# A change to a kernel

A Trainium2 kernel in Tile for eight cores. Each change is traced through the code before it is run; then its result is given, and at the end why.

## The reference

~~~python
import numpy as np
import jax
import jax.numpy as jnp
def _softmax(x, axis=-1):
    return jax.nn.softmax(x, axis=axis)
def _gelu(x):
    return jax.nn.gelu(x, approximate=True)
def _silu(x):
    return jax.nn.silu(x)
def _sigmoid(x):
    return jax.nn.sigmoid(x)
def _layernorm(x, axis=-1, eps=1e-5):
    m = jnp.mean(x, axis=axis, keepdims=True)
    v = jnp.var(x, axis=axis, keepdims=True)
    return (x - m) / jnp.sqrt(v + eps)
def _scatter_add(tgt, idx, src, axis=0):
    return tgt.at[idx].add(src)
def _segment_sum(src, seg, n):
    return jax.ops.segment_sum(src, seg, n)
kernel_name = 'mk_conv_seq_d1_conv_nhwc512_d904c1'
def setup_float32(seed: int = 0):
    np.random.seed(seed)
    _w = jnp.asarray
    def _rec_inputs():
        import jax
        import jax.numpy as jnp
        _gk = jax.random.key(0)
        x = 7.22e-05 + 1 * jax.random.normal(jax.random.fold_in(_gk, 1), (16, 32, 32, 512), jnp.float32)
        return x
    x = _rec_inputs()
    def _L0_conv_setup():
        import jax, jax.numpy as jnp
        import numpy as np
        N_HEADS = 8
        GROUPS = 32
        EPS = 1e-06
        def _group_norm(x, scale, bias):
            B, T, C = x.shape
            xg = x.reshape(B, T, GROUPS, C // GROUPS)
            mean = xg.mean(axis=(1, 3), keepdims=True)
            var = xg.var(axis=(1, 3), keepdims=True)
            xg = (xg - mean) * jax.lax.rsqrt(var + EPS)
            return xg.reshape(B, T, C) * scale + bias
        def _qkv_attention(qkv):
            bs, length, width = qkv.shape
            ch = width // (3 * N_HEADS)
            q, k, v = jnp.split(qkv, 3, axis=-1)
            scale = 1.0 / np.sqrt(np.sqrt(ch))
            q = (q * scale).reshape(bs * N_HEADS, length, ch)
            k = (k * scale).reshape(bs * N_HEADS, length, ch)
            v = v.reshape(bs * N_HEADS, length, ch)
            weight = jnp.einsum('btc,bsc->bts', q, k)
            weight = jax.nn.softmax(weight.astype(jnp.float32), axis=-1).astype(qkv.dtype)
            a = jnp.einsum('bts,bsc->btc', weight, v)
            return a.reshape(bs, length, -1)
        key = jax.random.key(0)
        ks = jax.random.split(key, 4)
        B, H, W, C = (16, 32, 32, 512)
        x = jax.random.normal(ks[0], (B, H, W, C), dtype=jnp.float32)
        norm_scale = jnp.ones((C,), dtype=jnp.float32)
        norm_bias = jnp.zeros((C,), dtype=jnp.float32)
        qkv_w = jax.random.normal(ks[1], (C, 3 * C), dtype=jnp.float32) / np.sqrt(C)
        qkv_b = jax.random.normal(ks[2], (3 * C,), dtype=jnp.float32) * 0.02
        proj_w = jax.random.normal(ks[3], (C, C), dtype=jnp.float32) / np.sqrt(C)
        proj_b = jnp.zeros((C,), dtype=jnp.float32)
        return {'x': x, 'norm_scale': norm_scale, 'norm_bias': norm_bias, 'qkv_w': qkv_w, 'qkv_b': qkv_b, 'proj_w': proj_w, 'proj_b': proj_b}
    _L0_conv_all = _L0_conv_setup()
    _L0_conv_in = {k: v for k, v in _L0_conv_all.items() if k in ('norm_scale', 'norm_bias', 'qkv_w', 'qkv_b', 'proj_w', 'proj_b', )}
    del _L0_conv_all
    return {
        "x": x,
        "L0_conv_norm_scale": _L0_conv_in["norm_scale"],
        "L0_conv_norm_bias": _L0_conv_in["norm_bias"],
        "L0_conv_qkv_w": _L0_conv_in["qkv_w"],
        "L0_conv_qkv_b": _L0_conv_in["qkv_b"],
        "L0_conv_proj_w": _L0_conv_in["proj_w"],
        "L0_conv_proj_b": _L0_conv_in["proj_b"],
    }
def reference_float32(x, L0_conv_norm_scale, L0_conv_norm_bias, L0_conv_qkv_w, L0_conv_qkv_b, L0_conv_proj_w, L0_conv_proj_b):
    import jax
    import jax.numpy as jnp
    def _L0_conv_ref(x, norm_scale, norm_bias, qkv_w, qkv_b, proj_w, proj_b):
        import jax, jax.numpy as jnp
        import numpy as np
        N_HEADS = 8
        GROUPS = 32
        EPS = 1e-06
        def _group_norm(x, scale, bias):
            B, T, C = x.shape
            xg = x.reshape(B, T, GROUPS, C // GROUPS)
            mean = xg.mean(axis=(1, 3), keepdims=True)
            var = xg.var(axis=(1, 3), keepdims=True)
            xg = (xg - mean) * jax.lax.rsqrt(var + EPS)
            return xg.reshape(B, T, C) * scale + bias
        def _qkv_attention(qkv):
            bs, length, width = qkv.shape
            ch = width // (3 * N_HEADS)
            q, k, v = jnp.split(qkv, 3, axis=-1)
            scale = 1.0 / np.sqrt(np.sqrt(ch))
            q = (q * scale).reshape(bs * N_HEADS, length, ch)
            k = (k * scale).reshape(bs * N_HEADS, length, ch)
            v = v.reshape(bs * N_HEADS, length, ch)
            weight = jnp.einsum('btc,bsc->bts', q, k)
            weight = jax.nn.softmax(weight.astype(jnp.float32), axis=-1).astype(qkv.dtype)
            a = jnp.einsum('bts,bsc->btc', weight, v)
            return a.reshape(bs, length, -1)
        b = x.shape[0]
        spatial = x.shape[1:-1]
        c = x.shape[-1]
        xf = x.reshape(b, -1, c)
        h = _group_norm(xf, norm_scale, norm_bias)
        qkv = h @ qkv_w + qkv_b
        h = _qkv_attention(qkv)
        h = h @ proj_w + proj_b
        return (xf + h).reshape(b, *spatial, c)
    def _gn(v, G=32, eps=1e-5):
        B_, H_, W_, C_ = v.shape
        g = v.reshape(B_, H_, W_, G, C_ // G)
        m = jnp.mean(g, axis=(1, 2, 4), keepdims=True)
        s = jnp.var(g, axis=(1, 2, 4), keepdims=True)
        return ((g - m) / jnp.sqrt(s + eps)).reshape(v.shape)
    def _ln_c(v, eps=1e-6):
        m = jnp.mean(v, axis=-1, keepdims=True)
        s = jnp.var(v, axis=-1, keepdims=True)
        return (v - m) / jnp.sqrt(s + eps)
    def _ln_t(v, eps=1e-5):
        m = jnp.mean(v, axis=-1, keepdims=True)
        s = jnp.var(v, axis=-1, keepdims=True)
        return (v - m) / jnp.sqrt(s + eps)
    def _to_tokens(v):
        B_, H_, W_, C_ = v.shape
        return v.reshape(B_, H_ * W_, C_)
    def _from_tokens(t, like):
        return t.reshape(like.shape)
    x = _L0_conv_ref(x, L0_conv_norm_scale, L0_conv_norm_bias, L0_conv_qkv_w, L0_conv_qkv_b, L0_conv_proj_w, L0_conv_proj_b)
    return x
_drawn_inputs = setup_float32
def setup_float32(seed=0):
    import zlib
    import numpy as np
    out = dict(_drawn_inputs(seed))
    spreads = {'L0_conv_norm_scale': (1.0, 0.6),
     'L0_conv_norm_bias': (0.0, 0.1),
     'L0_conv_proj_b': (0.0, 0.1)}
    factors = {'L0_conv_qkv_b': 8.0}
    for name, (base, spread) in spreads.items():
        noise = np.random.default_rng([zlib.crc32(name.encode()), seed]).standard_normal(out[name].shape)
        drawn = base * np.exp(spread * noise) if base else spread * noise
        out[name] = jnp.asarray(drawn.astype(out[name].dtype))
    for name, factor in factors.items():
        out[name] = (out[name] * factor).astype(out[name].dtype)
    return out
def setup_inputs():
    return {k: jnp.asarray(v).astype(jnp.bfloat16) for k, v in setup_float32(0).items()}
def reference(**inputs):
    out = reference_float32(**{k: v.astype(jnp.float32) for k, v in inputs.items()})
    return jax.tree.map(lambda v: v.astype(jnp.bfloat16), out)
~~~

## The kernel

This version passes the check below.

~~~python
import contextlib
import concourse.bass as bass
from concourse import mybir
from concourse.kernels.custom_comms.operand import get_peer_info
from concourse.libnrt import PhysicalAddress, ArmIdentity
BF = mybir.dt.bfloat16
F32 = mybir.dt.float32
ALU = mybir.AluOpType
ACTF = mybir.ActivationFunctionType
ENG = mybir.EngineType
Z_MIN, Z_MAX = 1e-20, 1e20
NH = 16
GP = 3
NS = NH - 3
VW = 66
def input_shard_spec():
    return {"x": (("core_a", "core_b", "hbm"), None, None, None)}
def kernel(tc, ins, outs):
    nc = tc.nc
    x = ins["x"].rearrange("b h w c -> (b h w) c")
    out = outs[0].rearrange("b h w c -> (b h w) c")
    gam, bet = ins["L0_conv_norm_scale"], ins["L0_conv_norm_bias"]
    qkv_w, qkv_b = ins["L0_conv_qkv_w"], ins["L0_conv_qkv_b"]
    proj_w, proj_b = ins["L0_conv_proj_w"], ins["L0_conv_proj_b"]
    halves = [(h, th) for h in range(NS, NH) for th in range(2)]
    stage = nc.dram_tensor("stage", [8, NS, 128, 512], BF)
    stage_s = {u: nc.dram_tensor(f"stage_{u[0]}_{u[1]}", [8, 64, 512], BF) for u in halves}
    with tc.sbuf_pool(name="const", bufs=1) as cp, \
         contextlib.ExitStack() as ps_stack:
        wp = ps_stack.enter_context(tc.sbuf_pool(name="work", bufs=3))
        psS = ps_stack.enter_context(tc.psum_pool(name="psS", bufs=3))
        psF = ps_stack.enter_context(tc.psum_pool(name="psF", bufs=2))
        x_sb = [cp.tile([128, 4, 512], BF, name=f"x{i}") for i in range(4)]
        xb_all = cp.tile([128, NH, 512], BF, name="xb_all")
        xb = [xb_all[:, h] for h in range(NH)]
        wq = cp.tile([128, 4, 1536], BF, name="wq")
        wpj = cp.tile([128, 4, 512], BF, name="wpj")
        prow = cp.tile([16, 128], BF, name="prow")
        prm = cp.tile([128, 16], F32, name="prm")
        mhalf = cp.tile([128, 4], F32, name="mhalf")
        ident = cp.tile([128, 128], BF, name="ident")
        ones = cp.tile([128, 2], BF, name="ones")
        junk = cp.tile([128, 2], F32, name="junk")
        warm = cp.tile([128, 512], BF, name="warm")
        gavg = [cp.tile([128, 128], F32, name=f"gavg{b}") for b in range(2)]
        vb = cp.tile([128, 512], BF, name="vb")
        pb = cp.tile([128, 512], BF, name="pb")
        xT = [cp.tile([128, 4, 1024], BF, name=f"xT{b}") for b in range(2)]
        q_all = cp.tile([128, NH, 8, 128], BF, name="q_all")
        qd = [q_all[:, h] for h in range(NH)]
        k_all = cp.tile([128, NH, 4, 128], BF, name="k_all")
        kT = [k_all[:, h] for h in range(NH)]
        v_all = cp.tile([128, NH, 8, VW], BF, name="v_all")
        v = [v_all[:, h] for h in range(NH)]
        o = [cp.tile([128, 512], BF, name=f"o{h}") for h in range(NS)]
        o_a = cp.tile([128, len(halves) - 1, 256], BF, name="oa")
        o_b = cp.tile([128, 1, 256], BF, name="ob")
        o_s = {u: o_a[:, i, :] for i, u in enumerate(halves[:-1])} | {halves[-1]: o_b[:, 0, :]}
        xs = cp.tile([128, len(halves), 256], BF, name="xs")
        pbs = cp.tile([128, 256], BF, name="pbs")
        rz = cp.tile([128, 2 * NH, 4], F32, name="rz")
        mv = [cp.tile([128, 4, 2], F32, name=f"mv{b}") for b in range(2)]
        ab = [cp.tile([128, 2, 4], F32, name=f"ab{b}") for b in range(2)]
        zok = cp.tile([128, 8 * NH], F32, name="zok")
        zcnt = cp.tile([128, 2], F32, name="zcnt")
        onesf = cp.tile([128, 128], F32, name="onesf")
        mine = cp.tile([16, 16], F32, name="mine")
        every = cp.tile([16, 8, 16], F32, name="every")
        flag = cp.tile([1, 1], F32, name="flag")
        flag_i = cp.tile([1, 1], mybir.dt.int32, name="flag_i")
        st1 = cp.tile([128, 4, 4, 6], F32, name="st1")
        xr = x.rearrange("(g t p) c -> g p t c", t=2, p=128)
        def load_x(eng, i):
            eng.dma_start(out=x_sb[i // 2][:, 2 * (i % 2):2 * (i % 2) + 2, :], in_=xr[i])
        def load_xT(b, t0, t1):
            nc.sync.dma_start_transpose(out=xT[b][:, :, t0:t1], in_=x[b * 1024 + t0:b * 1024 + t1, :])
        wr = qkv_w.rearrange("(k p) n -> p k n", p=128)
        load_x(nc.sync, 0)
        load_x(nc.scalar, 1)
        nc.scalar.dma_start(out=prow[0:4, :], in_=gam.rearrange("(k p) -> k p", p=128))
        nc.scalar.dma_start(out=prow[4:8, :], in_=bet.rearrange("(k p) -> k p", p=128))
        nc.scalar.dma_start(out=prow[8:16, :], in_=qkv_b[0:1024].rearrange("(k p) -> k p", p=128))
        load_x(nc.sync, 2)
        load_x(nc.sync, 3)
        load_xT(0, 0, 128)
        nc.sync.dma_start(out=wq[:, :, 0:512], in_=wr[:, :, 0:512])
        nc.sync.dma_start(out=wq[:, :, 512:1024], in_=wr[:, :, 512:1024])
        load_xT(0, 128, 512)
        load_xT(0, 512, 1024)
        nc.sync.dma_start(out=wq[:, :, 1024:1536], in_=wr[:, :, 1024:1536])
        nc.sync.dma_start(out=vb[:], in_=qkv_b[1024:1536].partition_broadcast(128))
        nc.sync.dma_start(out=pb[:], in_=proj_b[:].partition_broadcast(128))
        load_xT(1, 0, 512)
        load_xT(1, 512, 1024)
        nc.sync.dma_start(out=wpj[:], in_=proj_w.rearrange("(k p) n -> p k n", p=128))
        for i in range(4, 8):
            load_x(nc.sync, i)
        xsr = x[NS * 128:, :].rearrange("(u t) (c n) -> c t u n", t=64, c=2)
        for c in range(2):
            nc.sync.dma_start(out=xs[64 * c:64 * c + 64], in_=xsr[c])
            nc.sync.dma_start(out=pbs[64 * c:64 * c + 64, :], in_=proj_b[256 * c:256 * c + 256].partition_broadcast(64))
        CY = 1.0 / 1.95
        class Clock:
            pe, act, dve = 0.0, 0.0, 0.0
            f_free = [0.0, 0.0]
            f_next = 0
            s_free = [0.0, 0.0, 0.0]
            s_next = 0
            rows = 128
        ck = Clock()
        PJS = 530
        def pe_run(cost, rows, after):
            ck.pe = max(ck.pe, after)
            if rows != ck.rows:
                ck.pe += 109
                ck.rows = rows
            ck.pe += cost
        def f_at():
            return ck.f_free[ck.f_next]
        def f_begin(after=0.0):
            ck.pe = max(ck.pe, after, f_at())
        def pe_step(cost):
            pe_run(cost, 128, 0.0)
        def f_end(dve_cost):
            ck.dve = max(ck.dve, ck.pe + 200) + dve_cost
            ck.f_free[ck.f_next] = ck.dve + 150
            ck.f_next ^= 1
            return ck.dve + 150
        def f_tile(shape, dt):
            return psF.tile(shape, dt, name="F", tag="F")
        def stat_part(i):
            for k in range(2 * (i % 2), 2 * (i % 2) + 2):
                nc.vector.bn_stats(st1[:, k, i // 2, :], xT[1][:, k, (i // 2) * 256:(i // 2) * 256 + 256])
            ck.dve = max(ck.dve, ck.pe) + 660
            yield 20
        def var_of(mean, e2, var):
            nc.scalar.activation(var, mean, ACTF.Square)
            nc.vector.scalar_tensor_tensor(var, e2, 1e-6, var, ALU.add, ALU.subtract)
            nc.vector.tensor_scalar(var, var, 1e-6, None, ALU.max)
        def scale_offset(b, mg, rs):
            nc.vector.tensor_tensor(ab[b][:, 0, :], rs, prm[:, 0:4], ALU.mult)
            nc.vector.tensor_tensor(mg, mg, rs, ALU.mult)
            nc.vector.tensor_tensor(ab[b][:, 1, :], prm[:, 4:8], mg, ALU.subtract)
        def stat_end():
            for k in range(4):
                nc.vector.bn_aggr(mv[1][:, k, :], st1[:, k, :, :])
            m2 = wp.tile([128, 4], F32, name="m2")
            nc.vector.tensor_tensor(m2[:], mv[1][:, :, 0], mv[1][:, :, 0], ALU.mult)
            nc.vector.tensor_tensor(mv[1][:, :, 1], mv[1][:, :, 1], m2[:], ALU.add)
            ck.dve = max(ck.dve, ck.pe) + 1200
            stat_done.append(ck.dve + 200)
            yield 20
        stat_done = []
        def chain1():
            f_begin(stat_done[0])
            gp = f_tile([128, 4, 2], F32)
            nc.tensor.matmul(gp[:], gavg[1][:], mv[1][:], start=True, stop=True)
            gs = cp.tile([128, 4, 2], F32, name="gs1")
            mg = cp.tile([128, 4], F32, name="mg1")
            var = cp.tile([128, 4], F32, name="var1")
            nc.vector.tensor_copy(gs[:], gp[:])
            nc.vector.tensor_tensor(var[:], gs[:, :, 0], gs[:, :, 0], ALU.mult)
            nc.vector.scalar_tensor_tensor(var[:], gs[:, :, 1], 1e-6, var[:], ALU.add, ALU.subtract)
            nc.vector.tensor_scalar(var[:], var[:], 1e-6, None, ALU.max)
            nc.gpsimd.tensor_tensor(var[:], var[:], mhalf[:], ALU.pow)
            nc.vector.tensor_tensor(mg[:], gs[:, :, 0], prm[:, 0:4], ALU.mult)
            late.extend([mg, var])
            pe_step(300)
            f_end(700)
            ck.dve += 1000
            yield 300
        late = []
        def chain1_end():
            scale_offset(1, late[0][:], late[1][:])
            ck.dve += 500
            yield 20
        def normalise(b, k, t0, t1):
            nc.vector.tensor_scalar(xT[b][:, k, t0:t1], xT[b][:, k, t0:t1], ab[b][:, 0, k:k + 1],
                                    ab[b][:, 1, k:k + 1], ALU.mult, ALU.add)
            ck.dve = max(ck.dve, ck.pe) + 160 + (t1 - t0) * 0.3
        def normalise1(k):
            normalise(1, k, 0, 1024)
            yield 20
        def qk_tile(which, h):
            b, t0 = h // 8, (h % 8) * 128
            f_begin()
            ps = f_tile([128, 4, 128], F32)
            order = [(j, k) for j in range(4) for k in range(4)]
            if h == 0:
                order.sort(key=lambda jk: jk[1])
            for i, (j, k) in enumerate(order):
                col = which * 512 + j * 128
                nc.tensor.matmul(ps[:, j, :], wq[:, k, col:col + 128], xT[b][:, k, t0:t0 + 128],
                                 start=(i == 0), stop=(i == 15), skip_group_check=True)
                if i % 4 == 3:
                    pe_step(512 * CY)
                    if i < 15:
                        yield 263
            bias = prm[:, 8 + which * 4:12 + which * 4].unsqueeze(2)
            if which == 1:
                f_end(605)
                for j0, j1 in ((0, 1), (1, 4)) if h == 0 else ((0, 4),):
                    nc.vector.tensor_tensor(kT[h][:, j0:j1, :], ps[:, j0:j1, :],
                                            bias[:, j0:j1].to_broadcast([128, j1 - j0, 128]), ALU.add)
            else:
                q5 = qd[h][:].rearrange("p (j r) t -> p j r t", r=2)
                nc.vector.tensor_tensor(q5[:, :, 0, :], ps[:], bias.to_broadcast([128, 4, 128]), ALU.add)
                f_end(605)
                for d, s in ((64, 0), (0, 64)):
                    nc.vector.tensor_copy(q5[d:d + 64, :, 1, :], q5[s:s + 64, :, 0, :])
                    ck.dve += 210
            if h in qk_half or h == 0:
                qk_done[h] = ck.dve + 150
            qk_half.add(h)
            yield 263
        def v_tile(h):
            b, t0 = h // 8, (h % 8) * 128
            f_begin()
            ps = f_tile([128, 512], F32)
            for k in range(4):
                nc.tensor.matmul(ps[:], xT[b][:, k, t0:t0 + 128], wq[:, k, 1024:1536], start=(k == 0), stop=(k == 3))
                pe_step(512 * CY)
                if k < 3:
                    yield 263
            nc.vector.tensor_tensor(v[h][:, :, 0:64], ps[:].rearrange("p (a c) -> p a c", c=64),
                                    vb[:].rearrange("p (a c) -> p a c", c=64), ALU.add)
            v_done[h] = f_end(605)
            yield 263
        pt, exp_done, qk_done, v_done = {}, {}, {}, {}
        qk_half = set()
        def s_pair(p):
            hh, j = p // 4, p % 4
            h, th = hh // 2, hh % 2
            ps = psS.tile([128, 2, 512], F32, name="S", tag="S")
            for r in range(2):
                qr = qd[h][64 * r:64 * r + 64, 4 * th:4 * th + 4, :]
                if h >= NS:
                    qr = qd[h][64 * r:64 * r + 64].rearrange("p (j b) t -> p b j t", b=2)[:, :, :, 64 * th:64 * th + 64]
                nc.tensor.matmul(ps[:, r, :], kT[h][64 * r:64 * r + 64, j, :], qr, start=True, stop=True)
            if j == 0:
                pt[hh] = wp.tile([128, 4, 2, 512], BF, name="pt", bufs=4)
            nc.scalar.activation(pt[hh][:, j, :, :], ps[:], ACTF.Exp, scale=0.125)
            pe_run(512 * CY, 64, ck.s_free[ck.s_next])
            ck.act = max(ck.act, ck.pe + 200) + 905
            exp_done[p] = ck.s_free[ck.s_next] = ck.act + 150
            ck.s_next = (ck.s_next + 1) % 3
        a_t, aT_t, a_s = {}, {}, {}
        tr_ready, pj_ready = {}, {}
        def av_at(hh, j=3):
            return max(exp_done[4 * hh + j], f_at(), v_done[hh // 2])
        def av_mm(ps, hh, j):
            h = hh // 2
            for r in range(2):
                for tt in range(4):
                    c = (((tt ^ r) & 1) * 2 + tt // 2 if h >= NS else tt ^ r) * 128
                    nc.tensor.matmul(ps[:, tt, 0:65], pt[hh][:, j, r, c:c + 128], v[h][:, 2 * j + r, 0:65],
                                     start=(j == 0 and r == 0 and tt == 0), stop=(j == 3 and r == 1 and tt == 3),
                                     skip_group_check=True)
        def av_norm(ps, hh):
            h, th = hh // 2, hh % 2
            if h >= NS:
                a = a_s[h, th] = wp.tile([128, 4, 64], BF, name="as", bufs=5)
            else:
                if th == 0:
                    a_t[h] = wp.tile([128, 8, 64], BF, name="a", bufs=6)
                a = a_t[h][:, 4 * th:4 * th + 4, :]
            nc.vector.reciprocal(rz[:, hh, :].unsqueeze(2), ps[:, :, 64:65])
            nc.vector.tensor_tensor(a[:], ps[:, :, 0:64], rz[:, hh, :].unsqueeze(2).to_broadcast([128, 4, 64]), ALU.mult)
        def av_half(hh):
            f_begin(av_at(hh))
            ps = f_tile([128, 4, 128], F32)
            for j in range(4):
                av_mm(ps, hh, j)
                pe_step(8 * 33.4)
                if j < 3:
                    yield 0
            av_norm(ps, hh)
            done = f_end(555)
            if hh >= 2 * NS:
                tr_ready[hh // 2, hh % 2] = done
            elif hh % 2:
                tr_ready[hh // 2] = done
            yield 0
        def trs_mm(u, ps, copy):
            av = a_s.pop(u)[:].rearrange("p a c -> p (a c)")
            for m in range(2):
                nc.tensor.transpose(ps[:, m, :], av[:, m * 128:(m + 1) * 128], ident[:])
            aT_t[u] = wp.tile([128, 4, 64], BF, name="aTs", bufs=3)
            copy(aT_t[u][:], ps[:].rearrange("p m (j t) -> p (m j) t", j=2))
        def pjs_mm(u, ps):
            at = aT_t.pop(u)
            for k in range(4):
                for c in range(2):
                    nc.tensor.matmul(ps[64 * c:64 * c + 64, :], at[:, k, :], wpj[:, k, 256 * c:256 * c + 256],
                                     start=(k == 0), stop=(k == 3), skip_group_check=True)
            nc.vector.tensor_tensor(o_s[u], ps[:], xs[:, halves.index(u), :], ALU.add)
        def trs_tile(u):
            f_begin(tr_ready[u])
            trs_mm(u, f_tile([128, 2, 128], BF), nc.vector.tensor_copy)
            pe_step(131)
            pj_ready[u] = f_end(210)
            yield 131
        def pjs_tile(u):
            f_begin(pj_ready[u])
            pjs_mm(u, f_tile([128, 256], F32))
            pe_step(PJS)
            f_end(340)
            yield PJS
        def last_check(i, hs):
            rzf = rz[:, hs, :].rearrange("p a b -> p (a b)")
            ok = zok[:, hs.start * 4:hs.stop * 4]
            nc.vector.tensor_scalar(ok, rzf, Z_MIN, None, ALU.is_ge)
            nc.vector.scalar_tensor_tensor(ok, rzf, Z_MAX, ok, ALU.is_le, ALU.mult, accum_out=zcnt[:, i:i + 1])
        def finish_last():
            L = 2 * NH - 1
            av = psS.tile([128, 4, 128], F32, name="avl", tag="S")
            for j in range(4):
                av_mm(av, L, j)
            av_norm(av, L)
            last_check(0, slice(0, L))
            last_check(1, slice(L, L + 1))
            for th in range(2):
                trs_mm((NH - 1, th), psS.tile([128, 2, 128], BF, name="trl", tag="S"), nc.scalar.copy)
            for th in range(2):
                pjs_mm((NH - 1, th), f_tile([128, 256], F32))
            cnt = psS.tile([128, 16], F32, name="cnt", tag="S")
            for i in range(2):
                nc.tensor.matmul(cnt[:], onesf[:], zcnt[:, i:i + 1].to_broadcast([128, 16]), start=(i == 0), stop=(i == 1))
            nc.scalar.copy(mine[:], cnt[0:16, :])
        def tr_tile(hs):
            f_begin(tr_ready[hs[-1]])
            ps = f_tile([128, len(hs), 4, 128], BF)
            for i, h in enumerate(hs):
                av = a_t.pop(h)[:].rearrange("p a c -> p (a c)")
                for k in range(4):
                    nc.tensor.transpose(ps[:, i, k, :], av[:, k * 128:(k + 1) * 128], ident[:])
                pe_step(512 * CY)
            aT = wp.tile([128, 2, 4, 128], BF, name="aT", bufs=3)
            nc.vector.tensor_copy(aT[:, 0:len(hs)], ps[:])
            done = f_end(70 + 270 * len(hs))
            for i, h in enumerate(hs):
                aT_t[h] = aT[:, i]
                pj_ready[h] = done
            yield 263 * len(hs)
        def pj_tile(h):
            f_begin(pj_ready[h])
            ps = f_tile([128, 512], F32)
            at = aT_t.pop(h)
            for k in range(4):
                nc.tensor.matmul(ps[:], at[:, k, :], wpj[:, k, :], start=(k == 0), stop=(k == 3))
                pe_step(512 * CY)
                if k < 3:
                    yield 263
            nc.vector.tensor_tensor(o[h][:], ps[:], xb[h][:], ALU.add)
            f_end(605)
            yield 263
        def xb_tile(h):
            nc.gpsimd.tensor_tensor(xb[h][:], x_sb[h // 4][:, h % 4, :], pb[:], ALU.add)
        with tc.manual_schedule(engines={ENG.PE, ENG.Activation, ENG.DVE, ENG.Pool}):
            nc.vector.memset(warm[:], 0.0)
            nc.vector.memset(ones[:], 1.0)
            nc.scalar.activation(junk[:, 0:1], ones[:, 0:1], ACTF.Sqrt)
            nc.gpsimd.memset(ident[:], 1.0)
            nc.gpsimd.affine_select(out=ident[:], in_=ident[:], compare_op=ALU.is_equal, fill=0.0, base=0,
                                    pattern=[[-1, 128]], channel_multiplier=1)
            for b, n in ((0, 16 * 1024.0), (1, 16.0)):
                nc.gpsimd.memset(gavg[b][:], 1.0 / n)
                g3 = gavg[b][:].rearrange("p (a c) -> p a c", c=16)
                nc.gpsimd.affine_select(out=g3, in_=g3, compare_op=ALU.is_ge, fill=0.0, base=0,
                                        pattern=[[-16, 8], [0, 16]], channel_multiplier=1)
                nc.gpsimd.affine_select(out=g3, in_=g3, compare_op=ALU.is_ge, fill=0.0, base=15,
                                        pattern=[[16, 8], [0, 16]], channel_multiplier=-1)
            nc.gpsimd.memset(mhalf[:], -0.5)
            for h in range(8):
                nc.gpsimd.memset(v[h][:, :, 64:66], 1.0)
            wps = psF.tile([128, 512], F32, name="wps", tag="F")
            for i in range(5):
                nc.tensor.matmul(wps[:], warm[:, 0:128], warm[:], start=True, stop=True)
            prow_ps = f_tile([128, 16], BF)
            gram = psS.tile([128, 2, 512], F32, name="gram", tag="S")
            def gram_part(tb):
                for k in range(4):
                    xk = x_sb[tb // 4][:, tb % 4, k * 128:(k + 1) * 128]
                    nc.tensor.matmul(gram[:, 0, k * 128:(k + 1) * 128], xk, xk, start=(tb == 0 and k == 0),
                                     stop=(tb == 7 and k == 3), skip_group_check=True)
                    nc.tensor.matmul(gram[:, 1, k:k + 1], xk, ones[:, 0:1], start=(tb == 0 and k == 0),
                                     stop=(tb == 7 and k == 3), skip_group_check=True)
            for tb in range(8):
                gram_part(tb)
            nc.tensor.transpose(prow_ps[:], prow[:], ident[0:16, 0:16])
            wps = psS.tile([128, 512], F32, name="wps1", tag="S")
            for i in range(4):
                nc.tensor.matmul(wps[:], warm[:, 0:128], warm[:], start=True, stop=True)
            dscr = wp.tile([128, 4, 128], BF, name="dscr")
            for k in range(4):
                nc.vector.scalar_tensor_tensor(dscr[:, k, :], gram[:, 0, k * 128:(k + 1) * 128], 1.0, ident[:],
                                               ALU.mult, ALU.mult, accum_out=mv[0][:, k, 1:2])
            nc.vector.tensor_copy(mv[0][:, :, 0], gram[:, 1, 0:4])
            nc.vector.tensor_copy(prm[:], prow_ps[:])
            gp = psS.tile([128, 4, 2], F32, name="gp", tag="S")
            nc.tensor.matmul(gp[:], gavg[0][:], mv[0][:], start=True, stop=True)
            wps = psS.tile([128, 512], F32, name="wps2", tag="S")
            for i in range(5):
                nc.tensor.matmul(wps[:], warm[:, 0:128], warm[:], start=True, stop=True)
            mg = cp.tile([128, 4], F32, name="mg0")
            var = cp.tile([128, 4], F32, name="var0")
            var_of(gp[:, :, 0], gp[:, :, 1], var[:])
            nc.vector.tensor_tensor(mg[:], gp[:, :, 0], prm[:, 0:4], ALU.mult)
            nc.scalar.activation(var[:], var[:], ACTF.Sqrt)
            nc.vector.reciprocal(var[:], var[:])
            scale_offset(0, mg[:], var[:])
            for k in range(4):
                normalise(0, k, 0, 128)
            nc.scalar.activation(junk[:, 1:2], ones[:, 0:1], ACTF.Exp)
            def qk_part(ps, which, j0, j1):
                order = [(j, k) for k in range(4) for j in range(j0, j1)]
                if which:
                    order.sort()
                for i, (j, k) in enumerate(order):
                    col = which * 512 + j * 128
                    nc.tensor.matmul(ps[:, j - j0, :], wq[:, k, col:col + 128], xT[0][:, k, 0:128], start=(i == 0),
                                     stop=(i == len(order) - 1), skip_group_check=True)
            def q_evac(ps, j0, j1):
                q5 = qd[0][:].rearrange("p (j r) t -> p j r t", r=2)[:, j0:j1]
                nc.vector.tensor_tensor(q5[:, :, 0, :], ps[:], prm[:, 8 + j0:8 + j1].unsqueeze(2).to_broadcast([128, j1 - j0, 128]),
                                        ALU.add)
                for d, s in ((64, 0), (0, 64)):
                    nc.vector.tensor_copy(q5[d:d + 64, :, 1, :], q5[s:s + 64, :, 0, :])
            q01 = f_tile([128, 2, 128], F32)
            qk_part(q01, 0, 0, 2)
            k0 = psS.tile([128, 1, 128], F32, name="k0", tag="S")
            qk_part(k0, 1, 0, 1)
            k123 = f_tile([128, 3, 128], F32)
            qk_part(k123, 1, 1, 4)
            q_evac(q01, 0, 2)
            nc.scalar.activation(kT[0][:, 0, :], k0[:, 0, :], ACTF.Identity, bias=prm[:, 12:13])
            nc.vector.tensor_tensor(kT[0][:, 1:4, :], k123[:], prm[:, 13:16].unsqueeze(2).to_broadcast([128, 3, 128]), ALU.add)
            qk_half.add(0)
            qk_done[0] = 0.0
            s_pair(0)
            q23 = f_tile([128, 2, 128], F32)
            qk_part(q23, 0, 2, 4)
            s_pair(1)
            s_pair(2)
            q_evac(q23, 2, 4)
            for k in range(4):
                normalise(0, k, 128, 1024)
            for f in range(0, 3):
                xb_tile(f)
            ck.pe = 1700.0
            ck.rows = 64
            ck.dve = 4500.0
            ck.f_free = [1000.0, 2000.0]
            fill = []
            for i in range(8):
                fill.append((14 + 2 * i, 20, stat_part, (i,)))
            fill.append((35, 20, stat_end, ()))
            fill.append((38, 300, chain1, ()))
            fill.append((40, 20, chain1_end, ()))
            for k in range(4):
                fill.append((41 + k, 20, normalise1, (k,)))
            for h in range(NH):
                if h:
                    fill.append((h * 8 - 3, 1050, qk_tile, (0, h)))
                    fill.append((h * 8 - 1, 1050, qk_tile, (1, h)))
                fill.append((h * 8 + 4, 1050, v_tile, (h,)))
                if h < NH - 4:
                    if h % 2:
                        fill.append((min(101, h * 8 + 19), 526, tr_tile, ((h - 1, h),)))
                    fill.append((min(103 + h % 2 * 3, h * 8 + 22), 1050, pj_tile, (h,)))
                elif h < NS:
                    fill.append((h * 8 + 13 - h % 2, 263, tr_tile, ((h,),)))
                    fill.append((h * 8 + 15 - h % 2, 1050, pj_tile, (h,)))
                elif h < NH - 1:
                    for th in range(2):
                        fill.append((h * 8 + 3 + 2 * th, 131, trs_tile, ((h, th),)))
                        fill.append((h * 8 + 4 + 2 * th, PJS, pjs_tile, ((h, th),)))
            fill.sort(key=lambda f: f[0])
            fill_xb = list(range(3, NH))
            chain_fns = (stat_part, stat_end, chain1, chain1_end, normalise1)
            def ready(f):
                chain = [g for g in fill if g[2] in chain_fns]
                if chain and (f[2] in chain_fns and f is not chain[0] or f[2] in (qk_tile, v_tile) and f[3][-1] >= 8):
                    return 1e18
                if f[2] is chain1:
                    return stat_done[0] if stat_done else 1e18
                if f[2] is tr_tile:
                    return tr_ready.get(f[3][0][-1], 1e18)
                if f[2] is trs_tile:
                    return tr_ready.get(f[3][0], 1e18)
                if f[2] in (pj_tile, pjs_tile):
                    return pj_ready.get(f[3][0], 1e18)
                return 0.0
            credit, avq, hh_next, p0, job = 1500.0, [], 0, GP, None
            while p0 < 128 or job or avq and avq[0] < 2 * NH - 1 or fill:
                force = [f for f in fill if f[2] is qk_tile and f[3][1] * 8 <= p0 + GP - 1]
                s_at = None
                if p0 < 128 and not force and len(avq) <= 2 and (p0 + GP - 1) // 8 in qk_done or p0 >= 126 and p0 < 128:
                    s_at = max(ck.s_free[(ck.s_next + i) % 3] - 263 * i for i in range(GP))
                    s_at = max(s_at, qk_done[min(127, p0 + GP - 1) // 8])
                hungry = p0 >= 96 and ck.act < ck.pe + 500
                if s_at is not None and s_at <= ck.pe + 20 and (credit <= 0 or hungry):
                    what = 'S'
                elif job:
                    what = 'J'
                else:
                    av = None
                    if avq and avq[0] < 2 * NH - 1:
                        need = [f for f in fill if f[2] is v_tile and f[3][0] == avq[0] // 2]
                        if need:
                            force = force or need
                        else:
                            av = av_at(avq[0])
                    chain = [f for f in fill if f[2] in chain_fns]
                    if force and chain and force[0][3][-1] >= 8:
                        force = chain
                    cand = None
                    urgent = [f for f in fill if f[2] in (trs_tile, pjs_tile) and ready(f) <= ck.pe + 100]
                    for f in urgent + (force[:1] or fill):
                        if f[2] in (stat_part, stat_end, chain1_end, normalise1):
                            at = max(ck.pe, ck.dve - 1000, ready(f))
                        else:
                            at = max(f_at(), ready(f))
                        if at < 1e17 and (cand is None or at < cand[0] - 1):
                            cand = (at, f)
                            if at <= ck.pe:
                                break
                    opts = []
                    if av is not None:
                        opts.append((max(av, ck.pe + 20), 0, 'A'))
                    if cand:
                        opts.append((max(cand[0], ck.pe + 20), -1 if cand[1][2] is pjs_tile or cand[1][2] is trs_tile and p0 >= 126 or cand[1][3] == ((NS, 1),) and cand[1][2] is pjs_tile else 1 if credit > 0 or force else 3, 'F'))
                    if s_at is not None:
                        opts.append((max(s_at, ck.pe + 20), 2, 'S'))
                    what = min(opts)[2]
                    if what == 'A':
                        job = av_half(avq.pop(0))
                    elif what == 'F':
                        fill.remove(cand[1])
                        job = cand[1][2](*cand[1][3])
                if what != 'S':
                    cost = next(job, None)
                    if cost is None:
                        job = None
                    else:
                        credit -= cost
                    continue
                for p in range(p0, min(128, p0 + GP)):
                    s_pair(p)
                if fill_xb:
                    xb_tile(fill_xb.pop(0))
                    if not fill_xb:
                        nc.gpsimd.tensor_tensor(xs[:], xs[:], pbs[:].unsqueeze(1).to_broadcast([128, len(halves), 256]), ALU.add)
                if p0 == 3:
                    for h in range(8, NH):
                        nc.gpsimd.memset(v[h][:, :, 64:66], 1.0)
                    nc.gpsimd.memset(onesf[:], 1.0)
                p0 += GP
                credit, cum = 0.0, 0.0
                for f in fill:
                    cum += f[1]
                    credit = max(credit, cum / max(1, (f[0] - p0) // GP + 1))
                credit = max(credit, cum / max(1, (128 - p0) / GP + 1))
                while 4 * hh_next + 3 < min(p0, 128):
                    avq.append(hh_next)
                    hh_next += 1
            finish_last()
            ps_stack.close()
        group = [list(range(8))]
        outr = out.rearrange("(r h p) c -> r h p c", r=8, p=128)
        shared = [stage[:], *[stage_s[u][:] for u in halves], every[:]]
        with tc.collective(replica_groups=group, shared_outs=shared, sems=NS + len(halves) + 1) as cc:
            def send_half(u):
                i = halves.index(u)
                sem = cc.sems[NS + i]
                h, th = u
                if rank == 0:
                    cc.wait_inc(sem, 2 * inc, acquire=[stage_s[u][:]])
                    nc.sync.dma_start(out=outr[1:8, h, 64 * th:64 * th + 64, :], in_=stage_s[u][1:8])
                else:
                    for c in range(2):
                        cc.remote_dma(stage_s[u][rank][:, 256 * c:256 * c + 256], o_s[u][64 * c:64 * c + 64, :], remote_sem=sem,
                                      pid=peer.peer_pid, routing_id=peer.peer_routing_id, dma_engine_mask=peer.peer_dma_mask)
            def store_halves(tile, i0, n):
                o_r = outr[0].rearrange("h (b t) (c n) -> c t (h b) n", b=2, c=2)[:, :, 2 * NS + i0:2 * NS + i0 + n, :]
                for c in range(2):
                    nc.sync.dma_start(out=o_r[c], in_=tile[64 * c:64 * c + 64])
            n = len(halves)
            stores = {halves[2]: (o_a[:, 0:2], 0, 2), halves[-2]: (o_a[:, 2:], 2, n - 3), halves[-1]: (o_b, n - 1, 1)}
            for arm in tc.SwitchCoreId(engines=[ENG.Pool, ENG.SP]):
                rank, base, inc, peer = _route(arm)
                if rank == 0:
                    cc.wait_entry_barrier(synchronizes=shared)
                for h in range(NS):
                    if rank == 0:
                        nc.sync.dma_start(out=out[h * 128:(h + 1) * 128, :], in_=o[h][:])
                        cc.wait_inc(cc.sems[h], inc, acquire=[stage[:, h]])
                        nc.sync.dma_start(out=outr[1:8, h], in_=stage[1:8, h])
                    else:
                        cc.remote_dma(stage[rank, h], o[h][:], remote_sem=cc.sems[h], pid=peer.peer_pid,
                                      routing_id=peer.peer_routing_id, dma_engine_mask=peer.peer_dma_mask)
                for u in halves:
                    if rank == 0 and u in stores:
                        store_halves(*stores[u])
                    send_half(u)
            flag_sem = cc.sems[NS + len(halves)]
            cc.remote_dma_broadcast_einops(every[:], mine[:], remote_sem=flag_sem, repeat="R p f -> S p R f")
            cc.wait_inc(flag_sem, 16, acquire=[every[:]])
        nc.vector.tensor_reduce(flag[:], every[0:1, :, :], mybir.AxisListType.XY, ALU.min)
        nc.vector.tensor_scalar(flag_i[:], flag[:], 128.0 * 8 * NH - 0.5, None, ALU.is_ge)
        good = nc.values_load(flag_i[0:1, 0:1], min_val=0, max_val=1)
        with tc.If(good == 0, preferred_fallthrough_block=False):
            stage_f = nc.dram_tensor("stage_f", [8, NH, 128, 512], BF)
            with tc.sbuf_pool(name="safe", bufs=2) as sp, \
                 tc.psum_pool(name="safe_s", bufs=1) as fps, \
                 tc.psum_pool(name="safe_t", bufs=1) as fpt:
                o_f = sp.tile([128, NH, 512], BF, name="of", bufs=1)
                with tc.For_i(0, NH, 1) as h:
                    one = bass.ds(h, 1)
                    kh = sp.tile([128, 1, 512], BF, name="fk")
                    vh = sp.tile([128, 1, 8, VW], BF, name="fv")
                    qh = sp.tile([128, 1, 1024], BF, name="fq")
                    nc.scalar.copy(kh[:], k_all[:, one].rearrange("p h j s -> p h (j s)"))
                    nc.scalar.copy(vh[:], v_all[:, one])
                    nc.scalar.copy(qh[:], q_all[:, one].rearrange("p h b t -> p h (b t)"))
                    a = sp.tile([128, 8, 64], BF, name="fa")
                    with tc.For_i(0, 4, 1) as t2:
                        q2 = sp.tile([128, 1, 2, 128], BF, name="fq2")
                        nc.scalar.copy(q2[:], qh[:, 0, :].rearrange("p (u b t) -> p u b t", u=4, b=2)[:, bass.ds(t2, 1)])
                        for t in range(2):
                            sc = fps.tile([128, 2, 512], F32, name="fsc")
                            for r in range(2):
                                half = slice(64 * r, 64 * r + 64)
                                nc.tensor.matmul(sc[:, r, :], q2[half, 0, t ^ r, :], kh[half, 0, :], start=True, stop=True)
                            mx = sp.tile([128, 1], F32, name="fmx")
                            nc.vector.tensor_reduce(mx[:], sc[:], mybir.AxisListType.XY, ALU.max)
                            nc.vector.tensor_scalar(mx[:], mx[:], -0.125, None, ALU.mult)
                            pr = sp.tile([128, 2, 4, 128], BF, name="fpr")
                            z = sp.tile([128, 1], F32, name="fz")
                            nc.scalar.activation(pr[:].rearrange("p r j s -> p r (j s)"), sc[:], ACTF.Exp, bias=mx[:],
                                                 scale=0.125, accum_out=z[:])
                            pps = fpt.tile([128, 8, 128], BF, name="fpps")
                            for i in range(8):
                                nc.tensor.transpose(pps[:, i, :], pr[:, i // 4, i % 4, :], ident[:])
                            pT = sp.tile([128, 8, 128], BF, name="fpT")
                            nc.vector.tensor_copy(pT[:], pps[:])
                            aps = fpt.tile([128, 64], F32, name="faps")
                            for i in range(8):
                                nc.tensor.matmul(aps[:], pT[:, i, :], vh[:, 0, 2 * (i % 4) + i // 4, 0:64], start=(i == 0),
                                                 stop=(i == 7))
                            nc.vector.reciprocal(z[:], z[:])
                            nc.vector.tensor_scalar(a[:].rearrange("p (u b) c -> p u b c", b=2)[:, bass.ds(t2, 1), t, :],
                                                    aps[:].unsqueeze(1), z[:, 0:1], None, ALU.mult)
                    tps = fpt.tile([128, 4, 128], BF, name="ftps")
                    for k in range(4):
                        nc.tensor.transpose(tps[:, k, :], a[:, 2 * k:2 * k + 2, :].rearrange("p a c -> p (a c)"), ident[:])
                    aT = sp.tile([128, 4, 128], BF, name="faT")
                    nc.vector.tensor_copy(aT[:], tps[:])
                    ops = fpt.tile([128, 512], F32, name="fops")
                    for k in range(4):
                        nc.tensor.matmul(ops[:], aT[:, k, :], wpj[:, k, :], start=(k == 0), stop=(k == 3))
                    nc.vector.tensor_tensor(o_f[:, one, :], ops[:].unsqueeze(1), xb_all[:, one, :], ALU.add)
                with tc.collective(replica_groups=group, shared_outs=[stage_f[:]], sems=1, stream="safe") as cc:
                    for arm in tc.SwitchCoreId(engines=[ENG.Pool, ENG.SP]):
                        rank, base, inc, peer = _route(arm)
                        if rank == 0:
                            cc.wait_entry_barrier(synchronizes=[stage_f[:]])
                            nc.sync.dma_start(out=outr[0].rearrange("h p c -> p h c"), in_=o_f[:])
                            cc.wait_inc(cc.sems[0], inc, acquire=[stage_f[:]])
                            nc.sync.dma_start(out=outr[1:8], in_=stage_f[1:8])
                        else:
                            cc.remote_dma(stage_f[rank].rearrange("h p c -> p h c"), o_f[:], remote_sem=cc.sems[0], pid=peer.peer_pid,
                                          routing_id=peer.peer_routing_id, dma_engine_mask=peer.peer_dma_mask)
def _route(arm):
    rank = arm.logical % 8
    base = arm.logical - rank
    inc = sum(bin(get_peer_info(_pa(base + r), arm.pa).peer_dma_mask).count("1") for r in range(1, 8)) if rank == 0 else 0
    return rank, base, inc, get_peer_info(arm.pa, _pa(base)) if rank else None
def _pa(logical):
    for k in range(128):
        a = ArmIdentity(k, n=128)
        if a.logical == logical:
            return a.pa
    raise KeyError(logical)
~~~

## The check

Each version is built for the chip and then run in the instruction-level simulator with its race detector on. The run must end, and the outputs must be finite and agree with the reference within bounds. A version can fail by a data race, a semaphore race, a deadlock, NaN or inf, wrong values, a read of memory that it has not written, or a refusal by the build. The simulator fills memory that was never written with NaN and refuses most reads of bytes that still belong to an earlier tile. Tile gives a tile its slot at its first write; tiles of one tag take their slots in the order in which the code first writes them, while other ready work may be reordered; a deadlock over slots is found when the kernel is built.

## Change 1, to the kernel above

~~~diff
--- before.py
+++ after.py
@@ -86,8 +86,8 @@
         nc.sync.dma_start(out=wq[:, :, 0:512], in_=wr[:, :, 0:512])
         nc.sync.dma_start(out=wq[:, :, 512:1024], in_=wr[:, :, 512:1024])
         load_xT(0, 128, 512)
+        nc.sync.dma_start(out=wq[:, :, 1024:1536], in_=wr[:, :, 1024:1536])
         load_xT(0, 512, 1024)
-        nc.sync.dma_start(out=wq[:, :, 1024:1536], in_=wr[:, :, 1024:1536])
         nc.sync.dma_start(out=vb[:], in_=qkv_b[1024:1536].partition_broadcast(128))
         nc.sync.dma_start(out=pb[:], in_=proj_b[:].partition_broadcast(128))
         load_xT(1, 0, 512)
@@ -444,12 +444,12 @@
             s_pair(2)
             q_evac(q23, 2, 4)
             for k in range(4):
-                normalise(0, k, 128, 1024)
+                normalise(0, k, 128, 384)
             for f in range(0, 3):
                 xb_tile(f)
             ck.pe = 1700.0
             ck.rows = 64
-            ck.dve = 4500.0
+            ck.dve = 3500.0
             ck.f_free = [1000.0, 2000.0]
             fill = []
             for i in range(8):
@@ -547,6 +547,8 @@
                     continue
                 for p in range(p0, min(128, p0 + GP)):
                     s_pair(p)
+                if 6 <= p0 < 18:
+                    normalise(0, (p0 - 6) // GP, 384, 1024)
                 if fill_xb:
                     xb_tile(fill_xb.pop(0))
                     if not fill_xb:
~~~

### Trace

1. The diff, in order.
 - Hunk 1: on the SP queue the load of `wq[:, :, 1024:1536]` moves ahead of `load_xT(0, 512, 1024)`. Same bytes, no new names.
 - Hunk 2: the early `normalise(0, k, ...)` covers columns 128..383 of `xT[0]`, no longer 128..1023. `ck.dve` starts at 3500, so the build-time order of work can shift.
 - Hunk 3: after the S groups with `p0` = 6, 9, 12, 15, `normalise(0, (p0 - 6) // GP, 384, 1024)` is traced for k = 0, 1, 2, 3.

2. Hunk 1. Does any reader of V weights or of `xT[0]` lose its writer? Both DMAs still precede every reader in program order, and each fills its own tile, so Tile's waits cover them. The Trainium skill says transposes on different descriptor streams corrupt each other; all transposes stay on SP. Closed.

3. Hunk 2. Readers of columns 128..383 are h = 1 and 2 (`t0 = (h % 8) * 128`, so 128..255 and 256..383). Those are normalised before the loop. From h = 3 on (`t0` = 384), reads need hunk 3's writes. `normalise` is an in-place DVE op on bf16 SBUF with F32 scalars, legal at any width used here.

4. Hunk 3. Are all four k normalised before the first h = 3 tile is traced? The last, k = 3, comes after `s_pair(15..17)`. `qk_tile(0,3)` has key 21, but the key is no lower bound: the loop takes fills while `credit` is positive. The clock must be run.

5. Start. The first three `s_pair` calls leave `act` 3287 and `s_free` about [1627, 2532, 3437]. Then `pe` = 1700, credit 1500, `p0` = 3, giving `s_at` 2911.
 - `v_tile(0)` runs to pe 2859, credit 448.
 - q of h = 1 runs two chunks to pe 3384, credit −78, and S(3) is issued. pe 4281, `s_free` [5011, 5916, 6821].
 - Credit is the maximum of `cum` over remaining groups. The late entries near keys 111 and 119 set it at about 65443/38 = 1722.

6. `p0` = 6. q1 finishes; k1 is forced and ends at pe 5966, credit about 145, `qk_done[1]` 6921. `av_half(0)` costs no credit (pe 7035). `v_tile(1)` runs one chunk, credit −118, then S(6): pe 8194. k = 0 is normalised.

7. `p0` = 9, credit about 1712, `s_at` 10208. v1 finishes (923 left), q2 runs whole (−129, pe 10141), `av_half(1)` starts, and S(9) is issued after one of its chunks. pe 11305. k = 1 is normalised.

8. `p0` = 12, credit about 1731, `s_at` 13319. av(1) ends at pe 12215; `stat_part(0)`, k2 (pe 13266, credit 659), `stat_part(1)`, then three chunks of `v_tile(2)` bring credit to −150. S(12) follows: pe 14950, `s_free` [15680, 16585, 17490]. k = 2 is normalised. Both v2 and k2 read only columns below 384.

9. `p0` = 15, credit about 1719, `s_at` 16964. v2's last chunk leaves 1456 at pe 15322; av(2) ends at pe 16391 with the next F slot free at 16277. `stat_part(2)` leaves 1436. `stat_part(3)` is timed at 16806 by `ck.dve - 1000`, so the scan passes to key 21: `qk_tile(0,3)`, ready at 16277.
 - Options are F at (16411, 1) and S at (16964, 2), so F wins. Credit stays positive through all four chunks (1173, 910, 647, 384), so no S interrupts.
 - Every matmul of q3 is therefore traced before S(15), hence before `normalise(0, 3, 384, 1024)`.

10. Could Tile still order the write first? Its dependencies follow traced order. The matmul with k = 3 reads `xT[0][:, 3, 384:512]` holding raw x from the DMA; the later DVE write becomes a write-after-read and waits. No race, no NaN, and the bytes are written, so only values suffer. Two chunks of k3 (credit 121, −142) follow in the same way before S(15).

11. Size. For 128 channels of that block, q uses x where gam·x·rstd + offset belongs, with gam drawn as exp(0.6·n). That is about a quarter of q's sum with an error near 0.8 per channel, against q's own spread of about 1.4; the softmax of the whole 128-token block shifts. The key of k3 is wrong in j = 0, 1 too. The Z check does not see this, and its fallback would reuse the same q and k.

12. Remaining places: the later blocks of batch 0 (h = 4..7) come after S(15) and read normalised data; slots and banks are unchanged. Forecast: the run ends, with finite but wrong rows in token block 3 on each core. The margin is several chunks of credit, so small clock errors here would not save it; the unseen tolerance is the only doubt.

Verdict before the run: it gives wrong values (chance of passing: 6 in 100).

### Result

The version gave wrong values.

~~~text
AssertionError: relative error 5.672685e-02 > 2e-2
assert 0.05672684967624849 < 0.02
~~~

## Trying a fix

Step 9 found this fault: `qk_tile(0,3)` is traced before `normalise(0, 3, 384, 1024)`, giving the relative error 5.672685e-02 against 2e-2. A repair must hold blocks from h = 3 back until `p0` is 18, whatever the clock says; `ready` is where fills are admitted.

~~~diff
--- before.py
+++ after.py
@@ -482,4 +482,6 @@
                 chain = [g for g in fill if g[2] in chain_fns]
                 if chain and (f[2] in chain_fns and f is not chain[0] or f[2] in (qk_tile, v_tile) and f[3][-1] >= 8):
+                    return 1e18
+                if p0 < 18 and f[2] in (qk_tile, v_tile) and f[3][-1] >= 3:
                     return 1e18
                 if f[2] is chain1:
~~~

`p0` becomes 18 only after k = 3 is normalised, so every reader of columns from 384 on is traced after all four writes. Nothing starves: q and k of h = 3 are forced only once `p0 + GP - 1` reaches 24, and with the early fills closed an S group or an `av_half` remains an option. The shifted order could upset a later slot or chain choice, which is a small risk. Chance of passing: 88 in 100.

The patched version passed the check.

The pass confirms that gating `qk_tile` and `v_tile` in `ready` removes the wrong values; the patched version was not run on a chip. It cures the fault, giving up the emission of `qk_tile(0, 3)` before S(15). The cause's "A repair must hold blocks from h = 3 back until `p0` is 18" is too strong: finishing the normalises earlier, inside the loop or in `qk_tile` and `v_tile`, would also serve. The literal 18 has to follow the window `6 <= p0 < 18`.

## Why change 1 failed

Tile takes its dependencies in traced order, so an in-place write traced after a read of the same bytes only waits for that read and cannot supply it. The order here is chosen by the fill loop from `credit` and the build-time clock. The unchanged kernel was protected by `normalise(0, k, 128, 1024)` for all k before the loop. A chip would be harmed too (not run): it would execute the same instructions, and `Clock` acts only at build time.

The trace in hindsight. The forecast of wrong values was right, and step 9 decided it. Step 10 rightly turns the late write into a write-after-read, giving finite values and no race. Recounted, the clock holds: S groups leave `pe` at about 4281, 8194, 11304 and 14950; credits start near 1722, 1712, 1730 and 1719; k3 reaches 121 and −142. Step 11's size was an estimate, and the doubt about the tolerance in step 12 is settled by the run. No step guessed at left-out lines.

To carry over. When a producer is moved into a clock-driven emission loop at fixed trip numbers, either gate its consumers on it, as the patch does, or run the clock to find the first consumer actually emitted: sort keys such as 21 for `qk_tile(0, 3)` are not lower bounds on its emission.
